# A change to a kernel

A Trainium2 kernel in raw Bass. Each change is traced through the code before it is run; then its result is given, and at the end why.

## The inputs

The reference program's inputs, by name, type and shape:

~~~text
x: float32 [32, 56, 128]
ctx_1024: float32 [32, 1500, 128]
L0_attn_Wq: float32 [128, 128]
L0_attn_Wk: float32 [128, 128]
L0_attn_Wv: float32 [128, 128]
L0_attn_Wa: float32 [128, 16]
L0_attn_Wg: float32 [128, 128]
L0_attn_Wo: float32 [128, 128]
L0_attn_A_log: float32 [16]
L0_attn_dt_bias: float32 [16]
L0_attn_rms_w: float32 [8]
L0_xattn_Wq: float32 [128, 128]
L0_xattn_bq: float32 [128]
L0_xattn_Wk: float32 [128, 128]
L0_xattn_bk: float32 [128]
L0_xattn_Wv: float32 [128, 128]
L0_xattn_bv: float32 [128]
L0_ffn_Wr: float32 [8, 128]
L0_ffn_Wg: float32 [8, 512, 128]
L0_ffn_Wu: float32 [8, 512, 128]
L0_ffn_Wd: float32 [8, 128, 512]
L1_attn_wq: float32 [128, 128]
L1_attn_wk: float32 [128, 128]
L1_attn_wv: float32 [128, 128]
L1_attn_wo: float32 [128, 128]
L1_xattn_Wq: float32 [128, 128]
L1_xattn_bq: float32 [128]
L1_xattn_Wk: float32 [128, 128]
L1_xattn_bk: float32 [128]
L1_xattn_Wv: float32 [128, 128]
L1_xattn_bv: float32 [128]
L1_xattn_Wo: float32 [128, 128]
L1_xattn_bo: float32 [128]
L1_ffn_router_w: float32 [128, 8]
L1_ffn_w1: float32 [8, 128, 512]
L1_ffn_b1: float32 [8, 512]
L1_ffn_w2: float32 [8, 512, 128]
L1_ffn_b2: float32 [8, 128]
L1_ffn_sw1: float32 [128, 512]
L1_ffn_sb1: float32 [512]
L1_ffn_sw2: float32 [512, 128]
L1_ffn_sb2: float32 [128]
~~~

## The kernel

This version passes the check below. Parts that the changes do not touch are left out, as marked.

~~~python
from contextlib import ExitStack
import numpy as np
import concourse.bass as bass
from concourse import mybir
F32 = mybir.dt.float32
F32R = mybir.dt.float32r
ALU = mybir.AluOpType
ACT = mybir.ActivationFunctionType
AX_X = mybir.AxisListType.X
B, L, D = 32, 56, 128
NT = B * L
S = 1500
# ... lines 13 to 17 left out
ST, SW = 12, S // 12
SB = 500
E, F = 8, 512
FT = F // 128
TT = NT // 128
CAPACITY = min(max(4, -(-2 * 5 * NT // (4 * E))), NT)
SLOTS = E * CAPACITY
XW = D + 2
EPS_LN = 1e-5
EPS32 = float(np.finfo(np.float32).eps)
# ... lines 28 to 30 left out
def constants():
    p = np.arange(128)
    out = {}
    out["ident"] = np.eye(128)
    out["mean"] = np.full((128, 128), 1.0 / D)
    out["centre"] = np.eye(128) - 1.0 / D
    out["head_sum"] = (p[:, None] // DH == p[None] // DH) * 1.0
    out["head_mean"] = out["head_sum"] / DH
    out["ones"] = np.ones((128, 128))
# ... lines 40 to 42 left out
    out["head_in_pair"] = ((p[:, None] > L + 4) & (p[:, None] < L + 5 + 2 * H) & ((p[:, None] - L - 5) % H == np.arange(H)[None])) * 1.0
    rows = ((p[None] % 64 == p[:, None]) & (p[:, None] < L)) * 1.0
    rows[L:L + 2, 0:L] = rows[L + 2:L + 4, 64:64 + L] = -1.0
    rows[L + 4, L:64] = rows[L + 4, 64 + L:128] = 1.0
    out["row_of"] = rows
    i = np.arange(L)
    real = (p % 64 < L)[:, None]
    out["hide"] = np.where(i[None] <= p[:, None] % 64, 0.0, HIDE)
    out["hide_later"] = np.where((p[:, None] <= i[None]) | (p[:, None] > L + 4), 0.0, HIDE)
    out["diag"] = (real & (p[:, None] % 64 == i[None])) * 1.0
    out["head_of"] = (p[:, None] // DH == np.arange(H)[None]) * 1.0
    out["head_in_group"] = (p[:, None] % 32 // DH == np.arange(HG)[None]) * 1.0
    pos = np.arange(L, dtype=np.float32)
    freqs = (1.0 / np.float32(10000.0) ** (np.arange(0, DH, 2, dtype=np.float32) / np.float32(DH))).astype(np.float32)
    ang = pos[:, None] * freqs[None]
    out["cos"] = np.tile(np.repeat(np.cos(ang), 2, axis=1).T, (H, 1))
    out["sin"] = np.tile(np.repeat(np.sin(ang), 2, axis=1).T, (H, 1))
    out["rank"] = np.tile(float(E) - np.arange(E), (128, 1))
    nine = p % 32
    out["head_of_three"] = ((nine[:, None] // 9 == np.arange(3)[None]) & (nine[:, None] < 27)) * 1.0
    of = np.where(nine < 27, nine // 9, 0)
# ... lines 64 to 71 stand in the diff
    for k, a in out.items():
        at[k] = (n, a.shape[1])
        parts.append(a.astype(np.float32))
        n += a.shape[1]
    return np.concatenate(parts, axis=1), at
def spread(ap, axis, n):
    ap = ap.unsqueeze(axis)
    shape = list(ap.shape)
    shape[axis] = n
    return ap.broadcast_to(shape)
# ... lines 82 to 84 left out
    def __init__(self, sem, per=1, credit=2):
        self.sem, self.per, self.credit = sem, per, credit
    def inc(self, instruction):
        instruction.then_inc(self.sem, 1)
    def wait(self, engine, slot, k=None):
# ... lines 90 to 94 left out
def rolled(engine, n, slot, lag=None, slot2=None):
# ... lines 96 to 135 left out
        g.nc.tensor.matmul(g.bank(bank)[:, 0:CW], g.c["ident"], g.consts[:, 0:CW], start=True, stop=True)
class Back:
    def __init__(self, g, tag, project, bias=None):
        self.g, self.project, self.bias = g, project, bias
        self.projected, self.added = (g.semaphore(f"{tag}_{n}") for n in ("back", "back_added"))
    def on_pe(self, c, bank):
        g, nc = self.g, self.g.nc
        for n, (weight, source) in enumerate(self.project):
# ... lines 144 to 154 left out
class Normal:
    def __init__(self, g, ctx, tag, project=(), bias=None, split=False, early=0):
# ... lines 157 to 162 left out
    def on_pe(self, pe, then=None):
# ... lines 164 to 171 left out
        def back(c):
# ... lines 173 to 204 left out
    def on_dve(self, dve):
# ... lines 206 to 215 left out
        for c in range(CH):
            dve.wait_ge(self.rooted, c + 1)
            v.tensor_tensor(chunk(g.xn, c), g.bank(c)[:, 0:CW], chunk(self.sd, c), ALU.mult).then_inc(self.normed, 1)
# ... lines 219 to 226 left out
def begin(g):
    nc = g.nc
    with ExitStack() as ctx:
        sem = lambda n: g.semaphore(f"n1_{n}")
# ... lines 231 to 290 left out
        def _(dve):
# ... lines 292 to 294 left out
            nc.vector.memset(g.ps[:, 0:7, :], 0.0).then_inc(filled, 1)
            dve.wait_ge(warmed, 1)
            nc.vector.memset(g.bank(7), 0.0).then_inc(filled, 1)
            for c in range(CH):
                dve.wait_ge(rooted, c + 1)
                nc.vector.tensor_tensor(chunk(g.xn, c), g.bank(c)[:, 0:CW], chunk(sd, c), ALU.mult).then_inc(normed, 1)
            dve.wait_ge(normed, CH)
def retention(g, ahead):
    nc, c_ = g.nc, g.c
    with ExitStack() as ctx:
        sem = lambda n: g.semaphore(f"ret_{n}")
        sb = lambda n, s, t=F32: ctx.enter_context(nc.sbuf_tensor(f"ret_{n}", s, t))
# ... lines 307 to 316 left out
        limited, logged, cleared = sem("limited"), sem("logged"), sem("cleared")
# ... lines 318 to 327 left out
        def load_rows(sp, p):
            for k in range(2):
                source = g.sums_dram[p, :, 64 * k:64 * k + L]
                sp.dma_start(hid[p % 3][L + 2 * k:L + 2 * k + 2].bitcast(F32), source.rearrange("(l h) i -> l h i", l=2)).then_inc(rows_in[p % 3], 16)
        with nc.Block() as block:
# ... lines 333 to 340 left out
            def _(pe):
# ... lines 342 to 366 left out
                nc.tensor.matmul(g.bank(2)[:, 0:PAIRS * H], c_["until"], decay[:].rearrange("p a h -> p (a h)"), start=True, stop=True).then_inc(sums_out, 1)
# ... lines 368 to 379 left out
                    mm = nc.tensor.transpose(g.bank(7)[:, n * 128:n * 128 + 128], parts[:, 4 * n:4 * n + 4].rearrange("p a l h -> p (a l h)").bitcast(F32), c_["ident"])
# ... lines 381 to 383 left out
            def _(pool):
                for u in range(2):
                    nc.gpsimd.memset(vm[u][:], 0.0).then_inc(cleared, 1)
                nc.gpsimd.tensor_copy(rows_to[:], spread(c_["row_of"], 1, PAIRS)).then_inc(cleared, 1)
                for w in range(3):
                    nc.gpsimd.tensor_tensor(hid[w][:], spread(c_["hide_later"], 1, H), spread(c_["head_in_pair"], 2, L), ALU.add).then_inc(cleared, 1)
                pool.wait_ge(cleared, 6)
            @block.scalar
            def _(act):
                def square(c):
                    act.wait_ge(projected, c + 1)
                    bank = 2 * (c % 3)
                    nc.scalar.activation(sq[:, :, c * CW:(c + 1) * CW], g.ps[:, bank:bank + 2, 0:CW], ACT.Square).then_inc(squared, 1)
# ... lines 397 to 428 left out
            def _(dve):
                dve.wait_ge(a_done, 1)
                z_in = g.bank(7)[:, 0:PAIRS * H].rearrange("p (a h) -> p a h", h=H)
                nc.vector.tensor_tensor(t0[:], z_in, spread(g.w["dt_bias"][:], 1, PAIRS), ALU.add).then_inc(v_step, 1)
# ... lines 433 to 435 left out
                nc.vector.tensor_tensor(t0[:], t0[:], spread(g.w["A_log"][:], 1, PAIRS), ALU.mult).then_inc(v_step, 1)
                def limit(c):
                    dve.wait_ge(summed, c + 1)
                    nc.vector.tensor_scalar(sq[:, :, c * CW:(c + 1) * CW], g.ps[:, 6:8, 0:CW], 1e-24, None, ALU.max).then_inc(limited, 1)
                limit(0)
                for c in range(CH):
# ... lines 442 to 444 left out
                    if c == CH - 1:
                        dve.wait_ge(sums_split, 1)
                        nc.vector.scalar_tensor_tensor(out=parts[:, :, 1, :], in0=g.bank(2)[:, 0:PAIRS * H].rearrange("p (a h) -> p a h", h=H), scalar=-1.0,
                                                       in1=parts[:, :, 0, :].bitcast(F32), op0=ALU.mult, op1=ALU.subtract).then_inc(sums_split, 1)
                    dve.wait_ge(rooted, c + 1)
                    nc.vector.tensor_tensor(chunk(qt, c), g.bank(bank)[:, 0:CW], chunk(sq[:, 0, :], c), ALU.mult)
                    nc.vector.tensor_tensor(chunk(kt, c), g.bank(bank + 1)[:, 0:CW], chunk(sq[:, 1, :], c), ALU.mult).then_inc(scaled, 1)
# ... lines 452 to 554 left out
        with nc.Block() as block:
# ... lines 556 to 560 left out
            def _(pe):
# ... lines 562 to 564 left out
                for c in range(CH):
                    pe.wait_ge(squared2, c + 1)
                    nc.tensor.matmul(g.bank(4 + c)[:, 0:CW], c_["head_mean"], chunk(sq1, c), start=True, stop=True).then_inc(meaned, 1)
# ... lines 568 to 583 left out
            def _(dve):
                dve.wait_ge(g.late_in, 16 * (len(g.small) - len(EARLY)))
                for name in ("q", "k"):
                    plain, turned = (g.w[f"Rw{name}{t}"][:].rearrange("p (a two) -> p a two", two=2) for t in "TS")
                    nc.vector.tensor_scalar(turned[:, :, 0], plain[:, :, 1], -1.0, None, ALU.mult).then_inc(turned_in, 1)
                    nc.vector.tensor_copy(turned[:, :, 1], plain[:, :, 0]).then_inc(turned_in, 1)
                dve.wait_ge(turned_in, 4)
                for c in range(CH):
                    dve.wait_ge(squared2, c + 1)
                    dve.wait_ge(gated, c + 1)
                    nc.vector.scalar_tensor_tensor(out=chunk(ot, c), in0=chunk(ot, c), scalar=g.w["rms_w"][:, 0:1], in1=chunk(gt, c),
                                                   op0=ALU.mult, op1=ALU.mult).then_inc(gmul, 1)
                for c in range(CH):
                    dve.wait_ge(rooted2, c + 1)
                    dve.wait_ge(gmul, c + 1)
                    nc.vector.tensor_tensor(chunk(g.xn, c), chunk(ot, c), chunk(sq2, c), ALU.mult).then_inc(normed2, 1)
                dve.wait_ge(normed2, CH)
class ContextAhead:
    def __init__(self, g, ctx):
        sb = lambda n, s: ctx.enter_context(g.nc.sbuf_tensor(f"ctx_{n}", s, F32))
# ... lines 604 to 608 left out
    def load(self, sp, p, w):
        for k in range(2):
            for a, b in ((0, 112), (112, SW)):
                source = self.g.d["ctx"][p * 2 + k].rearrange("(p t) d -> p t d", t=ST)
                sp.dma_start(self.cx[w][k][a:b], source[a:b]).then_inc(self.loaded[w], 16)
# ... lines 614 to 620 left out
def context_attention(g, ahead):
    nc, c_ = g.nc, g.c
    scale = 1.0 / float(np.float32(D) ** 0.5)
    with ExitStack() as ctx:
        sem = lambda n: g.semaphore(f"ctx_{n}")
        flow = lambda n, per=1: Flow(sem(n), per)
        sb = lambda n, s, t=F32: ctx.enter_context(nc.sbuf_tensor(f"ctx_{n}", s, t))
# ... lines 628 to 678 left out
                    z_turned.inc(nc.tensor.transpose(g.bank(7)[:, TURN], z[:], c_["ident"]))
# ... lines 680 to 819 left out
class Ahead:
    def __init__(self, g, ctx, tag, n, fetch):
        nc = g.nc
        sem = lambda name: g.semaphore(f"{tag}_{name}")
        sb = lambda name, s, t=F32: ctx.enter_context(nc.sbuf_tensor(f"{tag}_{name}", s, t))
# ... lines 825 to 831 left out
    def load(self, sp, e, u):
        self.w_low.wait(sp, e - 2)
        for k in range(self.n):
            to, source = self.fetch(self.raw[u], e, k)
            sp.dma_start(to, source).then_inc(self.loaded[u], 16)
# ... lines 837 to 844 left out
class Choice:
# ... lines 846 to 848 left out
        sb = lambda n, *s: ctx.enter_context(nc.sbuf_tensor(f"{tag}_{n}", [128, *s], F32))
# ... lines 850 to 852 left out
        self.row, self.total, self.by_expert = sb("row", 8, TT), sb("total", E), sb("by_expert", E, TT)
# ... lines 854 to 858 left out
    def on_pe_logits(self, bank, first=0, last=TT):
# ... lines 860 to 871 left out
    def on_pe_turn(self, pe, bank):
        pe.wait_ge(self.ready, 1)
        self.g.nc.tensor.transpose(bank[0:E * TT, 0:128], self.by_expert[:].rearrange("p e t -> p (e t)"), self.g.c["ident"]).then_inc(self.turned, 1)
    def on_act_copy(self, act, bank):
        act.wait_ge(self.turned, 1)
        self.g.nc.scalar.copy(self.ct[:], bank[0:E * TT, 0:128]).then_inc(self.copied, 1)
# ... lines 878 to 881 left out
    def step(self, dve, instruction):
        self.steps += 1
        instruction.then_inc(self.stepped, 1)
        dve.wait_ge(self.stepped, self.steps)
    def wide(self, r):
        return spread(self.row[:, r, :], 2, E)
    def keep_logits(self, dve, bank):
        v = self.g.nc.vector
        dve.wait_ge(self.logits_out, 1)
        v.tensor_copy(self.logits[:].rearrange("p t e -> p (t e)"), bank[:, 0:TT * E]).then_inc(self.logits_kept, 1)
        dve.wait_ge(self.logits_kept, 1)
        self.step(dve, v.tensor_reduce(self.row[:, 0, :], self.logits[:], AX_X, ALU.max))
        v.tensor_tensor(self.tmp[:], self.logits[:], self.wide(0), ALU.subtract).then_inc(self.centred, 1)
# ... lines 895 to 921 left out
    def picked_both(self, dve):
        self.g.nc.vector.tensor_copy(self.row[:, 6, :], self.row[:, 3, :]).then_inc(self.picked, 1)
# ... lines 924 to 931 left out
    def running_counts(self, dve, parts):
        v = self.g.nc.vector
        for k in parts:
            n, a, b = 1 << k, self.scan[k % 2], self.scan[1 - k % 2]
            v.tensor_copy(b[:, :, 0:n], a[:, :, 0:n]).then_inc(self.stepped, 1)
            v.tensor_tensor(b[:, :, n:TT], a[:, :, n:TT], a[:, :, 0:TT - n], ALU.add).then_inc(self.stepped, 1)
# ... lines 938 to 951 left out
    def weights(self, dve, op):
# ... lines 953 to 956 left out
        v.tensor_tensor(self.by_expert[:].rearrange("p e t -> p t e"), self.w1[:], self.wide(5), ALU.mult).then_inc(self.ready, 1)
def experts_relu(g, ahead):
    nc = g.nc
    UN = CH * FT
    LAG = 3
    with ExitStack() as ctx:
        sem = lambda n: g.semaphore(f"ffn_{n}")
        flow = lambda n, per=1: Flow(sem(n), per)
        sb = lambda n, s, t=F32: ctx.enter_context(nc.sbuf_tensor(f"ffn_{n}", s, t))
# ... lines 966 to 968 left out
        ow = [sb(f"ow{u}", [128, CW]) for u in range(2)]
        weights = [sem(f"weights{u}") for u in range(2)]
        norm, pick = Normal(g, ctx, "n3", [(g.w["XWv"][:], g.xn)], g.w["Xbv"][:, 0:1], split=True), Choice(g, ctx, "top0", g.w["FWrT"][:])
# ... lines 972 to 977 left out
        later = lambda e: not isinstance(e, int) or e > 0
        back = lambda e, j, n: (e, j + 1 - n) if j >= n else (e - 1, UN + j + 1 - n)
        with nc.Block() as block:
            @block.sync
            def _(sp):
                def slot(e, u, h):
# ... lines 984 to 988 left out
                    sp.dma_start(cb[u][:], spread(g.ct_dram[e], 0, 128)).then_inc(weights[u], 16)
# ... lines 990 to 993 left out
            def _(pool):
# ... lines 995 to 998 left out
                def remainder(e, j):
                    high.wait(pool, e, j + 1)
                    down_out.wait(pool, *back(e, j, 4))
# ... lines 1002 to 1005 left out
                def slot(e, u, h):
                    for j in range(UN):
                        if later(e):
                            made.wait(pool, e, j + 1)
                            down_out.wait(pool, *back(e, j, 4))
# ... lines 1011 to 1031 left out
            def _(pe):
# ... lines 1033 to 1038 left out
                def down(e, u, j):
# ... lines 1040 to 1043 left out
                    if f == 0:
                        weighted.wait(pe, e - 1, c + 1)
                        if c == CH - 1:
                            pe.wait_ge(pick.copied, 1)
# ... lines 1048 to 1051 left out
                def slot(e, u, h):
                    for j in range(UN):
# ... lines 1054 to 1057 left out
                        made.wait(pe, *back(e, j, 2))
                        if not later(e):
# ... lines 1060 to 1066 left out
                            if j == 7:
                                pe.wait_ge(pick.logits_kept, 1)
# ... lines 1069 to 1082 left out
            def _(act):
                give(act, rectified)
                norm.on_act(act)
                def round_up(e, j):
                    made.wait(act, e, j + 1)
                    down_out.wait(act, *back(e, j, 4))
                    high.inc(nc.scalar.copy(hh[:, j % 4, :], hf[:, j % 4, :]))
                def slot(e, u, h):
                    for j in range(UN):
# ... lines 1092 to 1097 left out
                        made.wait(act, *back(e, j, 2))
# ... lines 1099 to 1105 left out
            def _(dve):
# ... lines 1107 to 1109 left out
                def remainder(e, j):
                    high.wait(dve, e, j + 1)
                    down_out.wait(dve, *back(e, j, 4))
# ... lines 1113 to 1138 left out
                def slot(e, u, h):
                    for j in range(UN):
                        low.wait(dve, *back(e, j, 4))
                        rectified.wait(dve, e, j + 1)
                        made.inc(v.tensor_tensor(hf[:, j % 4, :], rg[:, j % 2, :], g.bank(5 + 2 * (j % 2))[:, 0:CW], ALU.mult))
# ... lines 1144 to 1162 left out
def experts0(g):
    with ExitStack() as ctx:
        def fetch(raw, e, k):
            source = g.d[("FWgT", "FWuT", "FWdT")[k]][e]
            if k < 2:
                return raw[:, k, :], source
            return raw[:, k, :].rearrange("p (f d) -> p f d", d=D), source.rearrange("(f p) d -> p f d", p=128)
        ahead = Ahead(g, ctx, "ffn", 3, fetch)
        experts_relu(g, ahead)
def causal_attention(g):
    nc, c_ = g.nc, g.c
    scale = DH ** -0.5
    with ExitStack() as ctx:
        sem = lambda n: g.semaphore(f"rot_{n}")
        flow = lambda n, per=1: Flow(sem(n), per, 4 if n in ("centred", "divided") else 2)
        sb = lambda n, s, t=F32: ctx.enter_context(nc.sbuf_tensor(f"rot_{n}", s, t))
        qt, va = sb("qt", [128, NT]), sb("va", [128, B, D])
        kt, ot = sb("kt", [128, NT]), g.xn
        turned = [sb(f"turned{u}", [128, 2, CW]) for u in range(2)]
        norm = Normal(g, ctx, "n4")
        q_out, q_read, half, whole, v_made, v_kept = sem("q_out"), sem("q_read"), sem("half"), sem("whole"), sem("v_made"), sem("v_kept")
        sums_begun, laid = sem("sums_begun"), sem("laid")
        emptied, cleared = sem("emptied"), sem("cleared")
        unit, hidden4 = sb("unit", [128, 128], F32R), sb("hidden4", [128, HG * L], F32R)
        vm = [sb(f"vm{u}", [128, 4 * (D + 2 * DH)]) for u in range(2)]
        pp = [sb(f"pp{u}", [128, H, 64]) for u in range(2)]
        with nc.Block() as block:
            @block.tensor
            def _(pe):
# ... lines 1192 to 1208 left out
                                if b % 4 == 3:
                                    mm.then_inc(v_made, 1)
                pe.wait_ge(v_kept, 5)
# ... lines 1212 to 1225 stand in the diff
                    nc.gpsimd.memset(vm[u][:], 0.0).then_inc(laid, 1)
                for u in range(2):
                    nc.gpsimd.memset(pp[u][:], 0.0).then_inc(laid, 1)
# ... lines 1229 to 1244 left out
            def _(dve):
                norm.on_dve(dve)
                n = 0
                for c in range(CH):
                    for to in (qt[:], kt[:]):
# ... lines 1250 to 1252 left out
                        wide = lambda a: a.rearrange("p (b i) -> p b i", i=L)
                        by = lambda name: spread(c_[name], 1, CW // L)
                        nc.vector.tensor_tensor(wide(turned[n % 2][:, 0, :]), wide(g.bank(2 * (n % 2))[:, 0:CW]), by("cos"), ALU.mult)
                        nc.vector.tensor_tensor(wide(turned[n % 2][:, 1, :]), wide(g.bank(2 * (n % 2) + 1)[:, 0:CW]), by("sin"), ALU.mult).then_inc(half, 1)
# ... lines 1257 to 1385 left out
def head_attention(g):
    nc, c_ = g.nc, g.c
# ... lines 1388 to 1395 left out
    with ExitStack() as ctx:
        sem = lambda n: g.semaphore(f"hat_{n}")
        flow = lambda n, per=1: Flow(sem(n), per)
        sb = lambda n, s, t=F32: ctx.enter_context(nc.sbuf_tensor(f"hat_{n}", s, t))
# ... lines 1400 to 1409 left out
        om, on, rc = sb("om", [128, 3, L]), sb("on", [128, 2, L]), sb("rc", [128, 2 * L])
# ... lines 1411 to 1420 left out
        filled, biased, bias_out, cleared = (
            sem(n) for n in ("filled", "biased", "bias_out", "cleared"))
        obias = g.obias
# ... lines 1424 to 1430 left out
        with nc.Block() as block:
# ... lines 1432 to 1460 left out
            def _(pe):
# ... lines 1462 to 1522 left out
                def slot(p, u, h, keys, maxima, sums):
                    for i in range(IT):
# ... lines 1525 to 1531 left out
                        if sums and i == 0:
                            if isinstance(p, int) and p == 2:
                                pe.wait_ge(cleared, 3)
# ... lines 1535 to 1673 left out
            def _(dve):
                v = nc.vector
                dve.wait_ge(bias_out, 1)
                v.tensor_tensor(obias[:], g.bank(0)[:, 0:1], g.w["Hbo"][:], ALU.add).then_inc(biased, 1)
                norm.on_dve(dve)
                for u in range(2):
                    v.memset(vs[u][:, :, :, DH:V9], 1.0).then_inc(cleared, 1)
                dve.wait_ge(norm.logged, CH)
                v.memset(g.bank(PV), 1.0).then_inc(cleared, 1)
# ... lines 1683 to 1689 left out
                def pick(q):
# ... lines 1691 to 1704 left out
                def slot(p, u, h, keys, maxima, sums):
# ... lines 1706 to 1723 left out
                    if maxima:
# ... lines 1725 to 1730 left out
                        if isinstance(q, int) and q <= 1:
                            dve.wait_ge(cleared, 3)
                            dve.wait_ge(filled, 4)
                        shifted.inc(v.tensor_tensor(q3[1 - u][96:96 + ROWS].rearrange("p g c -> p (g c)").rearrange("p (r x) -> p r x", r=ROWS),
                                                    spread(g.bank(LAST)[96:96 + ROWS, 0:128], 1, ROWS),
                                                    spread(c_["own_chunk"][96:96 + ROWS, 0:ROWS], 2, 128), ALU.mult))
                staged(dve, B, slot)
                divide(B - 2)
                pick(B - 1)
# ... lines 1740 to 1765 left out
        slot(p, p % 2, p % 4, p < n, p - 1 < n, p - 2 < n, True)
class Route(Choice):
    def __init__(self, g, ctx, tag, router):
# ... lines 1769 to 1775 stand in the diff
        nc = self.g.nc
        pe.wait_ge((self.one, self.two)[k], 1)
        flat = self.hot[:, k].rearrange("p t e -> p (t e)")
        nc.tensor.matmul(bank[:, 224 * k:224 * k + 112], self.g.c["before"], flat, start=True, stop=True)
        nc.tensor.matmul(bank[:, 224 * k + 112:224 * k + 224], self.g.c["ones"], flat, start=True, stop=True).then_inc(self.tallied, 1)
    def take(self, dve, k):
        self.candidates(dve, k, (self.sc, self.rest)[k])
        v = self.g.nc.vector
        self.step(dve, v.tensor_reduce(self.row[:, 7, :], self.tmp[:], AX_X, ALU.max))
        v.tensor_tensor(self.hot[:, k], self.tmp[:], self.wide(7), ALU.is_equal).then_inc((self.one, self.two)[k], 1)
        dve.wait_ge((self.one, self.two)[k], 1)
    def place(self, dve, bank, k):
# ... lines 1788 to 1791 left out
        v.tensor_copy(a[:, 1:TT], by_tile(1)[:, 0:TT - 1]).then_inc(self.stepped, 1)
        self.steps += 2
        dve.wait_ge(self.stepped, self.steps)
        for n in (1, 2, 4, 8):
            v.tensor_copy(b[:, 0:n], a[:, 0:n]).then_inc(self.stepped, 1)
            v.tensor_tensor(b[:, n:TT], a[:, n:TT], a[:, 0:TT - n], ALU.add).then_inc(self.stepped, 1)
# ... lines 1798 to 1800 left out
        if k == 0:
            self.step(dve, v.tensor_tensor(self.total[:], a[:, TT - 1], by_tile(1)[:, TT - 1], ALU.add))
            self.step(dve, v.tensor_scalar(self.total[:], self.total[:], float(CAPACITY), None, ALU.min))
        self.step(dve, v.tensor_tensor(self.pos[:, k], by_tile(0), a, ALU.add))
        if k == 1:
            self.step(dve, v.tensor_tensor(self.pos[:, k], self.pos[:, k], spread(self.total[:], 1, TT), ALU.add))
        self.step(dve, v.scalar_tensor_tensor(out=self.hot[:, k], in0=self.pos[:, k], scalar=float(CAPACITY), in1=self.hot[:, k], op0=ALU.is_lt, op1=ALU.mult))
        self.step(dve, v.tensor_tensor(self.pos[:, k], self.pos[:, k], spread(self.g.c["slot_base"], 1, TT), ALU.add))
# ... lines 1809 to 1815 stand in the diff
            self.step(dve, v.tensor_reduce(self.row[:, 5 + k, :], self.w1[:], AX_X, ALU.add))
# ... lines 1817 to 1825 stand in the diff
    return nc.tensor.matmul(out, a_high, b_low, start=False, stop=stop, skip_group_check=True)
def experts1(g):
    nc, c_ = g.nc, g.c
    N, SETS, RAWS = E + 1, 6, 3
    UN = CH * FT
    RING, LAG, POOLED = 6, 4, 4
    HALF, PART = CAPACITY // 2, CAPACITY // 5
    LAST = FT * E
    GROUPS = [(0, 4), (4, 8), (8, 12), (12, 14)]
    with ExitStack() as ctx:
        sem = lambda n: g.semaphore(f"moe_{n}")
        sb = lambda n, s, t=F32: ctx.enter_context(nc.sbuf_tensor(f"moe_{n}", s, t))
        raw = [sb(f"raw{u}", [128, 2, F]) for u in range(RAWS)]
        wh, wl = ([sb(f"{n}{u}", [128, 2, F], F32R) for u in range(SETS)] for n in ("wh", "wl"))
        xh, xl = sb("xh", [128, NT], F32R), sb("xl", [128, NT], F32R)
        hf, hh, hl = sb("hf", [128, RING * CW]), sb("hh", [128, RING * CW], F32R), sb("hl", [128, RING * CW], F32R)
        b1, shared_b2 = sb("b1", [128, N, FT + 1]), sb("shared_b2", [128, 1])
        rows = [sb(f"rows{e}", [PART, 5, XW]) for e in range(E)]
# ... lines 1844 to 1852 stand in the diff
        w_high, w_low = ([sem(f"{n}{s}") for s in range(N)] for n in ("w_high", "w_low"))
        rounding, biases_in, biased = sem("rounding"), sem("biases_in"), sem("biased")
        x_high, x_low, rows_out, rows_kept, rows_doubled, named, sent_all = (
            sem(n) for n in ("x_high", "x_low", "rows_out", "rows_kept", "rows_doubled", "named", "sent_all"))
        up0, made0, high0, low0_pool, low0_dve, down0, mixed0 = (sem(n) for n in ("up0", "made0", "high0", "low0_pool", "low0_dve", "down0", "mixed0"))
        rows_in = [sem(f"rows_in{e}") for e in range(E)]
        turned, e_high, e_low, up, made, high_act, low, down, biased_out, turned_out, out_kept, lots_made = (
# ... lines 1860 to 1866 stand in the diff
        f128 = lambda f: slice(f * 128, f * 128 + 128)
        def low0_of(j):
            return (low0_pool, j + 1) if j < POOLED else (low0_dve, j + 1 - POOLED)
        with nc.Block() as block:
            @block.sync
            def _(sp):
                for s in range(N):
# ... lines 1874 to 1879 left out
                    if s == SETS - 1:
                        sp.wait_ge(sent_all, 16 * 2 * TT)
                        for e in range(E):
                            sp.dma_start(rows[e][:], g.slot_rows[e * CAPACITY:(e + 1) * CAPACITY].rearrange("(n p) c -> p n c", p=PART)).then_inc(rows_in[e], 16)
# ... lines 1884 to 1894 stand in the diff
                sp.wait_ge(stored, 16 * len(GROUPS))
            @block.gpsimd
            def _(pool):
# ... lines 1898 to 1904 left out
                for s in range(3):
                    split(s)
# ... lines 1907 to 1921 stand in the diff
                    for t in range(TT):
                        nc.gpsimd.indirect_dma_start(out=g.slot_rows, out_offset=bass.IndirectOffsetOnAxis(ap=pick.slot[:, k, t:t + 1], axis=0),
# ... lines 1924 to 1932 stand in the diff
            def _(pe):
                norm.on_pe(pe)
                pe.wait_ge(norm.normed, CH)
                pe.wait_ge(norm.logged, CH)
                pick.on_pe_logits(g.bank(3))
                for i, (a, b) in enumerate(GROUPS):
                    if i == 3:
                        pe.wait_ge(rows_kept, 1)
                    for t in range(a, b):
                        mm = nc.tensor.transpose(g.bank(i % 3)[:, (t - a) * D:(t - a + 1) * D], g.xn[:, t * 128:t * 128 + 128], c_["ident"])
# ... lines 1943 to 1945 left out
                def down_shared(j):
                    c, f = divmod(j, FT)
                    pe.wait_ge(*low0_of(j))
                    if f == 0 and c >= 2:
                        pe.wait_ge(pick.slotted, 2)
                    three(nc, g.bank(c)[:, 0:CW], wh[0][:, 1, f128(f)], wl[0][:, 1, f128(f)], ring0(hh, j), ring0(hl, j),
                          start=(f == 0), stop=(f == FT - 1)).then_inc(down0, 1)
                for j in range(UN):
# ... lines 1954 to 1959 left out
                    if j == 2:
                        pick.on_pe_tally(pe, g.bank(3), 0)
                    if j == 3:
                        pick.on_pe_tally(pe, g.bank(2), 1)
# ... lines 1964 to 1967 left out
                def turn(e):
# ... lines 1969 to 1971 left out
                    if e >= 3:
                        pe.wait_ge(out_kept, e - 2)
                    for n in range(5):
                        mm = nc.tensor.transpose(g.ps[:, 2:4, :].rearrange("p a b -> p (a b)")[:, n * PART if n < 4 else 512:(n * PART if n < 4 else 512) + PART],
                                                 rows[e][:, n, 0:D], c_["ident"][0:PART, 0:PART])
                    mm.then_inc(turned, 1)
                def turn_out(e):
# ... lines 1979 to 1982 left out
                    for n in range(5):
                        mm = nc.tensor.transpose(g.ps[0:PART, 2:4, :].rearrange("p a b -> p (a b)")[:, n * D:n * D + D], ot[e % 2][:, n * PART:(n + 1) * PART], c_["ident"])
# ... lines 1985 to 2025 left out
                    down_part(e, 1)
                down_part(E - 1, 2)
# ... lines 2028 to 2040 stand in the diff
                norm.on_act(act)
                for c in range(CH):
                    act.wait_ge(norm.normed, c + 1)
                    nc.scalar.copy(chunk(xh, c), chunk(g.xn, c)).then_inc(x_high, 1)
                pick.on_act_exp(act)
                nc.scalar.preload_act_table_set(SILU)
                act.wait_ge(norm.normed, CH)
                for i, (a, b) in enumerate(GROUPS):
                    act.wait_ge(rows_out, i + 1)
                    nc.scalar.copy(sent[:, 0, a:b, 0:D], g.bank(i % 3)[:, 0:(b - a) * D].rearrange("p (t d) -> p t d", d=D)).then_inc(rows_kept, 1)
# ... lines 2051 to 2073 left out
                def keep_high(e):
# ... lines 2075 to 2077 left out
                    nc.scalar.copy(eh[e % 2][:, 0:4 * PART], g.bank(2)[:, 0:4 * PART]).then_inc(e_high, 1)
                    nc.scalar.copy(eh[e % 2][:, 4 * PART:], g.bank(3)[:, 0:PART]).then_inc(e_high, 1)
# ... lines 2080 to 2085 left out
                for e in range(E):
                    for f in range(FT):
# ... lines 2088 to 2091 left out
                        nc.scalar.activation(ring(hf, n).rearrange("p (k x) -> p k x", k=2), g.ps[:, 4 + 2 * (n % 2):6 + 2 * (n % 2), 0:HALF],
# ... lines 2093 to 2101 left out
            def _(dve):
                v = nc.vector
                norm.on_dve(dve)
                pick.keep_logits(dve, g.bank(3))
                pick.probabilities(dve)
                pick.take(dve, 0)
                pick.without_best(dve, False)
                pick.take(dve, 1)
                pick.place(dve, g.bank(3), 0)
                pick.place(dve, g.bank(2), 1)
# ... lines 2112 to 2116 left out
                def mix(c):
                    dve.wait_ge(down0, FT * c + FT)
                    v.scalar_tensor_tensor(out=chunk(g.xt, c), in0=g.bank(c)[:, 0:CW], scalar=0.1, in1=chunk(g.xt, c), op0=ALU.mult, op1=ALU.add).then_inc(mixed0, 1)
# ... lines 2120 to 2122 left out
                        v.tensor_tensor(wl[s % SETS][:, k, :], raw[s % RAWS][:, k, :], wh[s % SETS][:, k, :].bitcast(F32), ALU.subtract).then_inc(w_low[s], 1)
                for j in range(POOLED, UN):
                    low_shared(j)
# ... lines 2126 to 2137 stand in the diff
                        dve.wait_ge(up, FT * (e - 1))
                    v.tensor_tensor(el[e % 2][:, 0:4 * PART], g.bank(2)[:, 0:4 * PART], eh[e % 2][:, 0:4 * PART].bitcast(F32), ALU.subtract).then_inc(e_low, 1)
                    v.tensor_tensor(el[e % 2][:, 4 * PART:], g.bank(3)[:, 0:PART], eh[e % 2][:, 4 * PART:].bitcast(F32), ALU.subtract).then_inc(e_low, 1)
# ... lines 2141 to 2145 left out
                def keep_sums(e):
                    dve.wait_ge(down, FT * e + FT)
                    if e >= 2:
                        dve.wait_ge(turned_out, e - 1)
                    v.tensor_scalar(ot[e % 2][:].rearrange("p (k x) -> p k x", k=2), g.ps[:, 0:2, 0:HALF], b1[:, e + 1, FT:FT + 1], None, ALU.add).then_inc(biased_out, 1)
                def keep_out(e):
# ... lines 2152 to 2158 stand in the diff
                        remainder(FT * e - 1)
                    remainder(FT * e)
                    if e:
# ... lines 2162 to 2164 left out
                    remainder(FT * e + 1)
                    remainder(FT * e + 2)
                    if e:
# ... lines 2168 to 2176 stand in the diff
                dve.wait_ge(biased, 1)
                for i, (a, b) in enumerate(GROUPS):
                    dve.wait_ge(joined, i + 1)
                    x = g.xt[:, a * 128:b * 128]
                    v.scalar_tensor_tensor(out=x, in0=g.bank(4 + i)[:, 0:(b - a) * 128], scalar=shared_b2[:, 0:1], in1=x, op0=ALU.add, op1=ALU.add).then_inc(added, 1)
def padded_heads(a):
    out = np.zeros((2, G, 32, a.shape[1]), a.dtype)
# ... lines 2184 to 2188 left out
SMALL = {
    "Wq": ("L0_attn_Wq", lambda a: a), "Wk": ("L0_attn_Wk", lambda a: a), "Wv": ("L0_attn_Wv", lambda a: a),
    "Wa": ("L0_attn_Wa", lambda a: a), "Wg": ("L0_attn_Wg", lambda a: a), "Wo": ("L0_attn_Wo", lambda a: a),
    "A_log": ("L0_attn_A_log", lambda a: np.tile(a, (128, 1))), "dt_bias": ("L0_attn_dt_bias", lambda a: np.tile(a, (128, 1))),
# ... lines 2193 to 2203 left out
    "rms_w": ("L0_attn_rms_w", lambda a: np.tile(a, H)[:, None]),
}
EARLY = ("Wq", "Wk", "Wa", "A_log", "dt_bias", "Wv")
def layouts(inputs):
    x = {"xT": inputs["x"].reshape(NT, D).T, "consts": constants()[0], "ctx": inputs["ctx_1024"],
         "FWgT": inputs["L0_ffn_Wg"].transpose(0, 2, 1), "FWuT": inputs["L0_ffn_Wu"].transpose(0, 2, 1),
         "FWdT": inputs["L0_ffn_Wd"].transpose(0, 2, 1), "ctxT": inputs["ctx_1024"].reshape(B, SW, ST, D).transpose(0, 3, 2, 1).reshape(B, D, S),
         "Mw1": np.concatenate([inputs["L1_ffn_sw1"][None], inputs["L1_ffn_w1"]]),
         "Mw2": np.concatenate([inputs["L1_ffn_sw2"][None], inputs["L1_ffn_w2"]]),
         "Mb1": np.concatenate([np.concatenate([inputs["L1_ffn_sb1"][None], inputs["L1_ffn_b1"]]).reshape(E + 1, FT, 128),
                                np.concatenate([inputs["L1_ffn_sb2"][None], inputs["L1_ffn_b2"]])[:, None, :]], axis=1).transpose(0, 2, 1)}
    for name, (source, lay) in SMALL.items():
        x[name] = lay(inputs[source])
    return {k: np.ascontiguousarray(v) for k, v in x.items()}
def decoder(nc, d, out, upto=99):
    g = Shared()
    g.nc, g.d, g.out, g.small = nc, d, out, list(SMALL)
    with ExitStack() as ctx:
        g.semaphores = []
        sb = lambda n, s, t=F32: ctx.enter_context(nc.sbuf_tensor(n, s, t))
        g.xt, g.xn, g.wide = sb("xt", [128, NT]), sb("xn", [128, NT]), sb("wide", [128, 2, TT * XW])
        g.spare = g.wide[:, :, 0:NT]
        _, at = constants()
        g.at = at
        g.consts = sb("constants", [128, sum(w for _, w in at.values())])
        g.c = {k: g.consts[:, a:a + w] for k, (a, w) in at.items()}
        g.w = {n: sb(f"w_{n}", list(d[n].shape)) for n in g.small}
        g.eps_ln, g.eps_rms, g.eps_alpha = sb("eps_ln", [128, 1]), sb("eps_rms", [128, 1]), sb("eps_alpha", [128, 1])
        g.ps = ctx.enter_context(nc.psum_tensor("banks", [128, 8, 512], F32))
# ... lines 2233 to 2239 stand in the diff
                  (experts0,), (causal_attention,),
                  (head_attention,), (experts1,)]
# ... lines 2242 to 2247 left out
def kernel(**inputs):
# ... lines 2249 to 2251 left out
    arrays = layouts({name: np.asarray(a) for name, a in inputs.items()})
    d = {name: nc.dram_tensor(name, a.shape, mybir.dt.from_np(a.dtype), kind="ExternalInput").ap() for name, a in arrays.items()}
    out = nc.dram_tensor("out", [D, NT], F32, kind="ExternalOutput").ap()
    decoder(nc, d, out)
    result = run_bass_kernel_spmd(nc, [arrays], core_ids=[0])
    return np.ascontiguousarray(result.results[0]["out"].T).reshape(B, L, D)
~~~

## The check

Each version is built for the chip and then run in the instruction-level simulator with its race detector on. The run must end, and the outputs must be finite and agree with the reference within bounds. A version can fail by a data race, a semaphore race, a deadlock, NaN or inf, wrong values, a read of memory that it has not written, or a refusal by the build. The simulator fills memory that was never written with NaN and refuses most reads of bytes that still belong to an earlier tile.

## Change 1, to the kernel above

~~~diff
--- before.py
+++ after.py
@@ -64,8 +64,7 @@
     out["spread_sum"] = ((p[:, None] // 32 == p[None] // 32) & (nine[:, None] == 9 * of[None] + 8)) * 1.0
     out["minus_ident"] = -np.eye(128)
     out["slot_base"] = np.tile(float(CAPACITY) * np.arange(E) - SLOTS, (128, 1))
-    token = np.arange(TT)[None] * 128 + p[:, None]
-    out["token_id"] = np.concatenate([token, NT + token], axis=1)
+    out["token_id"] = np.arange(TT + 1)[None] * 128.0 + p[:, None]
     out["own_chunk"] = (p[:, None] - 96 == np.arange(8)[None]) * 1.0
     at, parts = {}, []
     n = 0
@@ -1212,14 +1211,15 @@
                 keep_warm(g, 4, 2)
             @block.sync
             def _(sp):
-                sp.wait_ge(emptied, 2)
+                sp.wait_ge(emptied, 3)
                 sp.dma_start(g.slot_rows.rearrange("(n p) c -> p n c", p=128), spread(g.empty[:], 1, SLOTS // 128)).then_inc(cleared, 16)
-                sp.dma_start(g.token_rows.rearrange("(n p) c -> p n c", p=128), spread(g.empty[:, 0:D], 1, 2 * TT)).then_inc(cleared, 16)
+                sp.dma_start(g.token_rows.rearrange("(n p) c -> p n c", p=128), spread(g.empty[:, 0:D], 1, TT + 1)).then_inc(cleared, 16)
                 sp.wait_ge(cleared, 32)
             @block.gpsimd
             def _(pool):
                 nc.gpsimd.memset(g.empty[:, 0:D], 0.0).then_inc(emptied, 1)
-                nc.gpsimd.memset(g.empty[:, D:XW], 1.0).then_inc(emptied, 1)
+                nc.gpsimd.memset(g.empty[:, D + 1:XW], 0.0).then_inc(emptied, 1)
+                nc.gpsimd.tensor_copy(g.empty[:, D:D + 1].bitcast(mybir.dt.int32), c_["token_id"][:, TT:TT + 1]).then_inc(emptied, 1)
                 nc.gpsimd.tensor_copy(unit[:], c_["ident"]).then_inc(laid, 1)
                 nc.gpsimd.tensor_copy(hidden4[:].rearrange("p (h i) -> p h i", h=HG), spread(c_["hide"], 1, HG)).then_inc(laid, 1)
                 for u in range(2):
@@ -1769,7 +1769,7 @@
         super().__init__(g, ctx, tag, router)
         nc = g.nc
         self.slot = ctx.enter_context(nc.sbuf_tensor(f"{tag}_slot", [128, 2, TT], mybir.dt.int32))
-        self.share = ctx.enter_context(nc.sbuf_tensor(f"{tag}_share", [128, 2, TT], F32))
+        self.inverse = ctx.enter_context(nc.sbuf_tensor(f"{tag}_inverse", [128, TT], F32))
         self.one, self.two = (g.semaphore(f"{tag}_{n}") for n in ("one", "two"))
         self.tallied, self.slotted, self.shared = (g.semaphore(f"{tag}_{n}") for n in ("tallied", "slotted", "shared"))
     def on_pe_tally(self, pe, bank, k):
@@ -1809,7 +1809,7 @@
         self.step(dve, v.tensor_tensor(self.tmp[:], self.pos[:, k], self.hot[:, k], ALU.mult))
         self.step(dve, v.tensor_reduce(self.row[:, 4, :], self.tmp[:], AX_X, ALU.add))
         v.tensor_scalar(self.slot[:, k], self.row[:, 4, :], float(SLOTS), None, ALU.add).then_inc(self.slotted, 1)
-    def shares(self, dve):
+    def inverses(self, dve):
         v = self.g.nc.vector
         for k in range(2):
             self.step(dve, v.tensor_tensor(self.w1[:], self.sc[:], self.hot[:, k], ALU.mult))
@@ -1817,9 +1817,7 @@
         dve.wait_ge(self.slotted, 2)
         self.step(dve, v.tensor_tensor(self.row[:, 4, :], self.row[:, 5, :], self.row[:, 6, :], ALU.add))
         self.step(dve, v.tensor_scalar(self.row[:, 4, :], self.row[:, 4, :], EPS32, None, ALU.max))
-        self.step(dve, v.reciprocal(self.row[:, 7, :], self.row[:, 4, :]))
-        for k in range(2):
-            v.tensor_tensor(self.share[:, k], self.row[:, 5 + k, :], self.row[:, 7, :], ALU.mult).then_inc(self.shared, 1)
+        v.reciprocal(self.inverse[:], self.row[:, 4, :]).then_inc(self.shared, 1)
 def three(nc, out, a_high, a_low, b_high, b_low, start=True, stop=True):
     nc.tensor.matmul(out, a_high, b_high, start=start, stop=False, skip_group_check=True)
     nc.tensor.matmul(out, a_low, b_high, start=False, stop=False, skip_group_check=True)
@@ -1844,9 +1842,9 @@
         eh, el = ([sb(f"{n}{u}", [128, CAPACITY], F32R) for u in range(2)] for n in ("eh", "el"))
         ot = [sb(f"ot{u}", [128, CAPACITY]) for u in range(2)]
         ow = [sb(f"ow{u}", [PART, 5, D]) for u in range(2)]
-        back = [sb(f"back{u}", [128, 2, 4, D]) for u in range(2)]
+        back = [sb(f"back{i}", [128, 4, D]) for i in range(4)]
         sent = g.wide[:].rearrange("p k (t c) -> p k t c", c=XW)
-        lots = g.wide[:].rearrange("p k x -> p (k x)")[:, 0:2 * TT * D].rearrange("p (k t i) -> p k t i", k=2, t=TT)
+        lots = g.wide[:].rearrange("p k x -> p (k x)")[:, 0:TT * D].rearrange("p (t i) -> p t i", t=TT)
         norm = Normal(g, ctx, "n6", [(g.w[f"HWo{n}"][:], g.spare[:, n, :]) for n in range(2)], g.obias[:, 0:1], early=3)
         pick = Route(g, ctx, "top1", g.w["Rrouter"][:])
         raw_in = [sem(f"raw_in{u}") for u in range(RAWS)]
@@ -1860,7 +1858,7 @@
             sem(n) for n in ("turned", "e_high", "e_low", "up", "made", "high_act", "low", "down", "biased_out",
                              "turned_out", "out_kept", "lots_made"))
         out_sent = [sem(f"out_sent{e}") for e in range(E)]
-        back_in = [sem(f"back_in{u}") for u in range(2)]
+        back_in = [sem(f"back_in{i}") for i in range(4)]
         joined, added, stored = sem("joined"), sem("added"), sem("stored")
         ring0 = lambda t, j: t[:, (j % RING) * CW:(j % RING + 1) * CW]
         ring = lambda t, j: t[:, (j % FT) * CAPACITY:(j % FT + 1) * CAPACITY]
@@ -1884,11 +1882,8 @@
                 for e in range(E):
                     sp.wait_ge(out_sent[e], 16 * 5)
                 for i, (a, b) in enumerate(GROUPS):
-                    if i >= 2:
-                        sp.wait_ge(joined, i - 1)
-                    for k in range(2):
-                        source = g.token_rows[k * NT + a * 128:k * NT + b * 128].rearrange("(t p) d -> p t d", p=128)
-                        sp.dma_start(back[i % 2][:, k, 0:b - a, :], source).then_inc(back_in[i % 2], 16)
+                    source = g.token_rows[a * 128:b * 128].rearrange("(t p) d -> p t d", p=128)
+                    sp.dma_start(back[i][:, 0:b - a, :], source).then_inc(back_in[i], 16)
                 for i, (a, b) in enumerate(GROUPS):
                     sp.wait_ge(added, i + 1)
                     sp.dma_start(g.out[:, a * 128:b * 128], g.xt[:, a * 128:b * 128]).then_inc(stored, 16)
@@ -1907,15 +1902,17 @@
                 for c in range(CH):
                     pool.wait_ge(x_high, c + 1)
                     nc.gpsimd.tensor_tensor(chunk(xl, c), chunk(g.xn, c), chunk(xh, c).bitcast(F32), ALU.subtract).then_inc(x_low, 1)
-                nc.gpsimd.tensor_copy(sent[:, :, :, D].bitcast(mybir.dt.int32), c_["token_id"].rearrange("p (k t) -> p k t", k=2)).then_inc(named, 1)
-                nc.gpsimd.memset(sent[:, :, :, D + 1], 0.0).then_inc(named, 1)
+                nc.gpsimd.tensor_copy(sent[:, :, :, D].bitcast(mybir.dt.int32), spread(c_["token_id"][:, 0:TT], 1, 2)).then_inc(named, 1)
                 for i, (a, b) in enumerate(GROUPS):
                     pool.wait_ge(rows_kept, i + 1)
                     nc.gpsimd.tensor_copy(sent[:, 1, a:b, 0:D], sent[:, 0, a:b, 0:D]).then_inc(rows_doubled, 1)
                 for j in range(POOLED):
                     pool.wait_ge(high0, j + 1)
                     nc.gpsimd.tensor_tensor(ring0(hl, j), ring0(hf, j), ring0(hh, j).bitcast(F32), ALU.subtract).then_inc(low0_pool, 1)
-                pool.wait_ge(named, 2)
+                for k in range(2):
+                    pool.wait_ge((pick.one, pick.two)[k], 1)
+                    nc.gpsimd.tensor_copy(sent[:, k, :, D + 1], pick.row[:, 2 + k, :]).then_inc(named, 1)
+                pool.wait_ge(named, 3)
                 pool.wait_ge(rows_doubled, len(GROUPS))
                 for k in range(2):
                     pool.wait_ge(pick.slotted, k + 1)
@@ -1924,9 +1921,11 @@
                                                      in_=sent[:, k, t, :], in_offset=None, bounds_check=SLOTS - 1, oob_is_err=False).then_inc(sent_all, 16)
                 def send(e):
                     pool.wait_ge(out_kept, e + 1)
+                    if e:
+                        pool.wait_ge(out_sent[e - 1], 16 * 5)
                     for n in range(5):
                         nc.gpsimd.indirect_dma_start(out=g.token_rows, out_offset=bass.IndirectOffsetOnAxis(ap=rows[e][:, n, D:D + 1].bitcast(mybir.dt.int32), axis=0),
-                                                     in_=ow[e % 2][:, n, :], in_offset=None, bounds_check=2 * NT - 1, oob_is_err=False).then_inc(out_sent[e], 16)
+                                                     in_=ow[e % 2][:, n, :], in_offset=None, bounds_check=NT + 127, compute_op=ALU.add).then_inc(out_sent[e], 16)
                 for e in range(E):
                     send(e)
             @block.tensor
@@ -2028,13 +2027,11 @@
                 down_part(E - 1, 3)
                 pe.wait_ge(out_kept, E - 1)
                 turn_out(E - 1)
-                pe.wait_ge(lots_made, 2)
+                pe.wait_ge(lots_made, 1)
                 for i, (a, b) in enumerate(GROUPS):
-                    pe.wait_ge(back_in[i % 2], 32 * (i // 2 + 1))
+                    pe.wait_ge(back_in[i], 16)
                     for t in range(a, b):
-                        for k in range(2):
-                            mm = nc.tensor.matmul(g.bank(4 + i)[:, (t - a) * 128:(t - a + 1) * 128], back[i % 2][:, k, t - a, :], lots[:, k, t, :],
-                                                  start=(k == 0), stop=(k == 1))
+                        mm = nc.tensor.matmul(g.bank(4 + i)[:, (t - a) * 128:(t - a + 1) * 128], back[i][:, t - a, :], lots[:, t, :], start=True, stop=True)
                     mm.then_inc(joined, 1)
             @block.scalar
             def _(act):
@@ -2126,12 +2123,12 @@
                     if j in (4, 8, 12):
                         rest(2 + j // 4)
                     if j == 6:
-                        pick.shares(dve)
+                        pick.inverses(dve)
                     if j % FT == 1 and j >= 9:
                         mix((j - 9) // FT)
                 mix(2)
                 mix(3)
-                dve.wait_ge(pick.shared, 2)
+                dve.wait_ge(pick.shared, 1)
                 def keep_low(e):
                     dve.wait_ge(e_high, 2 * e + 2)
                     if e >= 2:
@@ -2152,7 +2149,8 @@
                     dve.wait_ge(turned_out, e + 1)
                     if e >= 2:
                         dve.wait_ge(out_sent[e - 2], 16 * 5)
-                    v.tensor_copy(ow[e % 2][:].rearrange("p n d -> p (n d)"), g.ps[0:PART, 2:4, :].rearrange("p a b -> p (a b)")[:, 0:5 * D]).then_inc(out_kept, 1)
+                    v.tensor_tensor(ow[e % 2][:], g.ps[0:PART, 2:4, :].rearrange("p a b -> p (a b)")[:, 0:5 * D].rearrange("p (n d) -> p n d", d=D),
+                                    rows[e][:, :, D + 1:D + 2].broadcast_to([PART, 5, D]), ALU.mult).then_inc(out_kept, 1)
                 keep_low(0)
                 for e in range(E):
                     if e:
@@ -2168,9 +2166,9 @@
                         keep_out(e - 1)
                     if 2 <= e <= 4:
                         rest(SETS + e - 2)
-                    if e in (1, 2):
+                    if e == 1:
                         dve.wait_ge(sent_all, 16 * 2 * TT)
-                        v.tensor_tensor(lots[:, e - 1], spread(c_["ident"], 1, TT), spread(pick.share[:, e - 1], 2, 128), ALU.mult).then_inc(lots_made, 1)
+                        v.tensor_tensor(lots[:], spread(c_["ident"], 1, TT), spread(pick.inverse[:], 2, 128), ALU.mult).then_inc(lots_made, 1)
                 remainder(LAST - 1)
                 keep_sums(E - 1)
                 keep_out(E - 1)
@@ -2233,7 +2231,7 @@
         g.bank = lambda k: g.ps[:, k, :]
         g.obias, g.empty = sb("obias", [128, 1]), sb("empty", [128, XW])
         g.slot_rows = nc.dram_tensor("slot_rows", [SLOTS, XW], F32).ap()
-        g.token_rows = nc.dram_tensor("token_rows", [2 * NT, D], F32).ap()
+        g.token_rows = nc.dram_tensor("token_rows", [NT + 128, D], F32).ap()
         g.ct_dram = nc.dram_tensor("expert_weights", [E, NT], F32).ap()
         g.sums_dram = nc.dram_tensor("decay_sums", [PAIRS, 2 * H, 128], F32).ap()
         stages = [(begin,), (retention_and_context,),
~~~

### Trace

1. The diff in order.
 - `constants()`: `token_id` goes from 28 columns to 15.
 - Attention sync and pool blocks: `emptied` 2→3; `token_rows` is cleared with TT+1 copies; `g.empty` column D becomes an int id and D+1 becomes 0.0.
 - `Route`: `share` [128,2,14] becomes `inverse` [128,14]; `shares` becomes `inverses`, with one `shared` increment.
 - `back`: 2 buffers become 4; `lots` is halved; `back_in` goes from 2 to 4 semaphores.
 - Sync: one load per group, and the `joined` wait goes.
 - Pool: `named` is 1 + 2 increments; column D+1 comes from `pick.row[:, 2 + k, :]`.
 - `send`: waits on `out_sent[e-1]`; adding scatter, new bounds.
 - PE: one matmul per tile. DVE: `keep_out` multiplies, and one `lots` write remains.
 - `token_rows`: [1920, D].

2. Sizes. NT = 1792, TT = 14, CAPACITY = ceil(17920/32) = 560, SLOTS = 4480, PART = 112, XW = 130. Column 14 of `token_id` holds 1792+p, so ids run 0..1919. The clear writes 15·128 = 1920 rows, the whole of `token_rows`. `bounds_check=NT + 127` = 1919 admits exactly those. The slot clear is 35·128 = 4480 rows.

3. Is `g.empty` complete before the clear reads it? Columns 0:128 come from one memset, column 129 from the second, column 128 from the int copy. Each increments `emptied`, and sync waits for 3. The three write disjoint bytes, so the Q7 cores' lack of a mutual barrier does not matter. Both clears add 16 to `cleared`, and 32 is awaited. This closes.

4. Space and shapes. `back` was 2·2·4·128·4 = 8192 B per partition and is now 4·4·128·4 = 8192 B. `share`→`inverse` and `token_id` shrink. `lots` uses 14·128 = 1792 of 3640 columns, both operands of its multiply being [128,14,128]. Two more semaphores are small growth; the total count cannot be formed from the printed lines.

5. The weight column. For k=0 the pool waits `pick.one` ≥ 1, then copies row 2, [128,14], to `sent[:, 0, :, 129]`; k=1 waits `pick.two` and copies row 3. The writers of rows 2 and 3 are in left-out lines. The printed `take` writes `hot` after `candidates` and a stepped reduce, and `picked_both` also treats row 3 as the second value. Printed later writes touch rows 4, 5, 6 and 7, not 2 or 3. `named` reaches 1+1+1 = 3 before any scatter; every byte of a sent row is then present.

6. Can the pool's new waits form a cycle? They stand after the four `low0_pool` increments, so PE's shared down steps up to j=3 are already fed. DVE reaches both `take` calls after logits, without anything the pool has yet to give in the printed lines. Tallies 0 and 1 need only `one` and `two` plus PE progress. No cycle appears.

7. Arithmetic. Formerly share = p_k/max(sum, EPS32) with p_k masked by capacity. Now a kept row carries raw p_k and the sum is inverted once. An overflowing pair has `hot` 0, so its slot is SLOTS = 4480, above SLOTS-1, and is skipped. The inverse is finite. `inverses` increments `shared` once and DVE waits 1. One `lots_made` increment at e=1 follows `sent_all` ≥ 448, and PE waits 1.

8. `keep_out`. Output [112,5,128], PSUM input 640 columns of banks 2 and 3, SBUF input column 129 broadcast. One PSUM input is legal for VectorE. `rows[e]` was transposed by PE before `turned_out`, though its wait is in a left-out line. For an empty slot the weight is 0.0 and the expert output is finite, so the product is zero. `ow[e % 2]` is reused after `out_sent[e-2]` = 80.

9. Back loads. Sync waits for all eight `out_sent` at 80, then loads group i into its own `back[i]`; `back_in[i]` reaches 16 once. The dropped `joined` wait guarded reuse that no longer exists. Groups 4, 4, 4, 2 fit. `back.T @ diag` lands in bank 4+i as before.

10. The adding scatter across experts. A token chosen by experts 0 and 3 is added twice to one row. `send(3)` waits `out_sent[2]` ≥ 80 and so on down, so e=1 starts after all five of e=0 landed, and e=7 after e=6. Real tokens are ordered across experts.

11. Inside one DMA: are indices unique? DMA n of expert e takes slots e·560+n·112 .. +111. An empty slot s carries 1792 + s%128, and 112 consecutive slots give distinct residues. A token goes to an expert once. Unique, as the Trainium skill's DMA page requires of one scatter.

12. Between the five DMAs of one expert: can two name the same row? Take e=0 with 400 tokens. Slots 400..559 are empty. DMA n=3 covers 336..447, including empty 400..431, residues 16..47. DMA n=4 covers 448..559: residues 64..127 for 448..511 and 0..47 for 512..559. Rows 1808..1839 are named by both. This happens for any expert with fewer than 432 tokens, since the empty tail then exceeds 128 slots. The mean is at most 3584/8 = 448, so a load 17 below the mean is enough, and one expert of eight being there is very likely.

13. What orders n=3 against n=4? The loop issues them back to back, with waits only before n=0. The Trainium skill's DMA page says that DMAs through the same engine are not ordered, and that an accumulate beside another access of the same bytes needs a wait on the earlier semaphore. No line supplies it. The old code had ids of 1.0's bit pattern in empty slots, out of bounds and skipped, so this overlap is new.

14. Does it matter for values? Every addend to rows 1792..1919 is zero and no load reads past row 1791. The outputs stay right; only a byte-level race report can come of it. The old unordered scatters to `slot_rows` had distinct rows, so their passing does not show that overlapping ones are tolerated.

15. Weighing. Values, waits, space and first writes hold. The remaining fault is the unordered read-modify-write of shared dummy rows by scatters of one expert. It depends on expert loads and on the detector resolving indirect addresses. The forecast is a data race on `token_rows`, with a pass nearly as likely.

Verdict before the run: it fails with a data race (chance of passing: 47 in 100).

### Result

The version failed with a data race.

~~~text
RaceCondition: Single-core race (core 0)
READ(token_rows) without proper synchronization with prior op WRITE(token_rows) that updates moe_out_sent2 to 64, but this READ only waited on moe_out_sent2 >= 0. Both are SDMA packets (numbered per (queue, engine) ring, over the whole run, in the order their producers registered them): prior is packet #41 on SWDGE queue 0 (qPoolDynamic) engine 10; current is packet #42 on SWDGE queue 0 (qPoolDynamic) engine 12: different SDMA engines of one queue, and nothing but a waited semaphore orders packets across engines. Remedy: wait the earlier DMA's semaphore before issuing the later one, or keep ev [cut]
Prior Instruction I-11334 :  PL DMACopy out=[dt.float32@token_rows_set:[[128, 1920], [1, 128]]] in=[dt.float32@moe_ow0_set+384:[[640, 112], [1, 128]], dt.int32@moe_rows2_set+518:[[650, 112], [1, 1]], R[Pool_val_1919_11332]] queue=qPoolDynamic mode=Copy oob_is_err=True cce_op=AluOpType.add single_packet=False ant_dge_precooked=False  update:S[moe_out_sent2]+=16
Current Instruction I-11337 :  PL DMACopy out=[dt.float32@token_rows_set:[[128, 1920], [1, 128]]] in=[dt.float32@moe_ow0_set+512:[[640, 112], [1, 128]], dt.int32@moe_rows2_set+648:[[650, 112], [1, 1]], R[Pool_val_1919_11335]] queue=qPoolDynamic mode=Copy oob_is_err=True cce_op=AluOpType.add single_packet=False ant_dge_precooked=False  update:S[moe_out_sent2]+=16
~~~

## Trying a fix

Steps 12 and 13 found this. Current I-11337 is `send(2)` n=4 (`ow0`+512, `rows2`+648); prior I-11334 is n=3 (+384, +518), whose increment brings `moe_out_sent2` to 64. The `compute_op=ALU.add` scatter needs that count waited on before the next n is issued.

~~~diff
--- before.py
+++ after.py
@@ -1925,4 +1925,6 @@
                         pool.wait_ge(out_sent[e - 1], 16 * 5)
                     for n in range(5):
+                        if n:
+                            pool.wait_ge(out_sent[e], 16 * n)
                         nc.gpsimd.indirect_dma_start(out=g.token_rows, out_offset=bass.IndirectOffsetOnAxis(ap=rows[e][:, n, D:D + 1].bitcast(mybir.dt.int32), axis=0),
                                                      in_=ow[e % 2][:, n, :], in_offset=None, bounds_check=NT + 127, compute_op=ALU.add).then_inc(out_sent[e], 16)
~~~

Each adding scatter now starts after all earlier ones of its expert have landed, and `send` already waits 80 between experts. Within one DMA the 112 ids are distinct. The totals stay 80, and each new wait counts only increments already issued by the pool, so no cycle arises. The remaining risk lies behind this stop: rows 2 and 3 of `pick.row` are written in left-out lines, so the final values are untested. Chance of passing: 87 in 100.

The patched version passed the check.

The run confirms that waiting between an expert's five scatters removes the race, and that values and build hold; the patched version was not run on a chip. The patch cures the fault with real ordering. It gives up the overlap of those scatters, even where an expert's rows are all distinct, and keeps the whole change. The point that the patch's forecast left open, the left-out writers of `pick.row`, passed the check too. No other printed place needs mending.

## Why change 1 failed

The rule that decides is the Trainium skill's, from its DMA page: the same engine or queue does not order a DMA's read after an earlier DMA's write, a wait on the earlier DMA's completion semaphore does, and an accumulate reads its destination and writes it later, so a write that lands in between is lost. Before the change, empty slots held the bits of 1.0 as an id, out of bounds and skipped through `oob_is_err=False`, and real tokens never repeat within an expert.

On a chip only zeros meet in rows no load reads, so results would survive (not run).

The trace in hindsight. The cause was found before the run: steps 12 and 13 decided it and hold. For expert 2, whose slots are 1120..1679, the starting residue differs, yet the limit of 432 tokens is the same. On step 15's doubt, the first report came at expert 2's last pair, though experts 0 and 1 issue their scatters in the same unwaited way. That suggests that the detector resolves indirect addresses, and that expert 2 had a short enough load. Step 14's reading that values stay right is supported by the code, but the failing run stopped before it could show it. Step 5 rested on left-out writers of rows 2 and 3; the patched version keeps those lines, and the check accepts them.

To carry over. When a scatter turns from a skipped plain write into an accumulate with in-range dummy rows, check that the ids, the dummy ones included, are distinct across all DMAs in flight together, not just inside one DMA, or wait between the DMAs.
